# A change to a kernel

A Trainium2 kernel in Tile for eight cores. Each change is traced through the code before it is run; then its result is given, and at the end why.

## The inputs

From the reference program:

~~~python
kernel_name = 'mk_xattn_ffn_d2_seqx_r4_cc5652'
~~~

The reference program's inputs, by name, type and shape, before any split over the cores:

~~~text
x: bfloat16 [8, 512, 256]
ctx_1024: bfloat16 [8, 64, 256]
mask_Bx1x1xS2_ff0: bfloat16 [8, 1, 1, 64]
L0_xattn_wq: bfloat16 [256, 256]
L0_xattn_bq: bfloat16 [256]
L0_xattn_wk: bfloat16 [256, 256]
L0_xattn_bk: bfloat16 [256]
L0_xattn_wv: bfloat16 [256, 256]
L0_xattn_bv: bfloat16 [256]
L0_xattn_wo: bfloat16 [256, 256]
L0_xattn_bo: bfloat16 [256]
L0_ffn_w_router: bfloat16 [256]
L0_ffn_w_block: bfloat16 [256, 256]
L1_xattn_Wq: bfloat16 [256, 256]
L1_xattn_bq: bfloat16 [256]
L1_xattn_Wk: bfloat16 [256, 256]
L1_xattn_bk: bfloat16 [256]
L1_xattn_Wv: bfloat16 [256, 256]
L1_xattn_bv: bfloat16 [256]
L1_xattn_Wo: bfloat16 [256, 256]
L1_xattn_bo: bfloat16 [256]
L1_ffn_gate_w: bfloat16 [8, 256]
L1_ffn_gate_up_proj: bfloat16 [8, 2048, 256]
L1_ffn_down_proj: bfloat16 [8, 256, 1024]
~~~

## The kernel

This version passes the check below.

~~~python
import numpy as np
import ml_dtypes
import concourse.bass as bass
from concourse import mybir
A = mybir.AluOpType
F = mybir.ActivationFunctionType
AX = mybir.AxisListType
f32 = mybir.dt.float32
f16 = mybir.dt.float16
bf16 = mybir.dt.bfloat16
GROUPS = [list(range(8))]
C8 = ("core_a", "core_b", "hbm")
def input_shard_spec():
    return {
        "x": (C8, None, None),
        "ctx_1024": (C8, None, None),
        "mask_Bx1x1xS2_ff0": (C8, None, None, None),
        "L1_ffn_gate_up_proj": (C8, None, None),
        "L1_ffn_down_proj": (C8, None, None),
    }
def _consts():
    p = np.arange(128)[:, None]
    c = np.arange(128)[None, :]
    ident = (p == c).astype(np.float32)
    kmask = 0.25 * (p // 16 == np.arange(8)[None, :])
    m2 = ((p >= 64) == (np.arange(32)[None, :] >= 16)).astype(np.float32)
    ind = np.zeros((128, 8, 128), np.float32)
    for j in range(8):
        ind[:, j, :] = -1.0 * ((p < 48) & (p % 16 == 2 * j + (c >= 64)))
    ones = np.ones((128, 128), np.float32)
    tri = (p < c).astype(np.float32)
    return np.concatenate([ident, kmask, m2, ind.reshape(128, -1), ones, tri], 1).astype(ml_dtypes.bfloat16)
def kernel(tc, ins, outs):
    nc = tc.nc
    out = outs[0]
    cst = nc.inline_tensor(_consts(), name="cst_tab")
    iot = nc.inline_tensor(np.arange(1, 1025, dtype=np.float16)[None, :], name="iota_tab")
    NCST = cst.shape[1]
    with tc.tile_pool(name="wp", bufs=1) as wp, tc.tile_pool(name="sp", bufs=1) as sp, \
            tc.tile_pool(name="tp", bufs=2) as tp, \
            tc.tile_pool(name="ps", bufs=2, space=bass.MemoryType.PSUM) as ps:
        V, S, T, G = nc.vector, nc.scalar, nc.tensor, nc.gpsimd
        def psS(dt=f32, n=1024):
            return ps.tile([128, n], dt, name="psS", tag="S", bufs=2)
        def psA(dt=f32, n=512):
            return ps.tile([128, n], dt, name="psA", tag="a", bufs=3)
        nc.scalar.preload_act_table_set("natural_log_exp_and_others")
        xb = sp.tile([128, 4, 256], bf16, name="xb", tag="xh", bufs=3)
        xsrc = ins["x"].rearrange("b (p j) d -> p (b j) d", p=128)
        nc.sync.dma_start(out=xb[:, 0:2], in_=xsrc[:, 0:2])
        nc.sync.dma_start(out=xb[:, 2:4], in_=xsrc[:, 2:4])
        ck = sp.tile([128, 168], bf16, name="ck")
        nc.scalar.dma_start(out=ck[:], in_=cst[:, 0:168])
        cx = sp.tile([64, 256], bf16, name="cx")
        nc.sync.dma_start(out=cx[:], in_=ins["ctx_1024"].rearrange("b k d -> (b k) d"))
        wraw = [sp.tile([128, 4, 2, 256], bf16, name="wraw0", tag="wr0"), sp.tile([128, 6, 2, 256], bf16, name="wraw1", tag="wr1")]
        wtr = sp.tile([128, 4, 2, 256], bf16, name="wtr", tag="wtr")
        slots = {"L0_xattn_wk": (0, 0), "L0_xattn_wq": (0, 1), "L0_xattn_wv": (0, 2), "L0_xattn_wo": (0, 3), "L0_ffn_w_block": (1, 4),
                 "L1_xattn_Wk": (1, 0), "L1_xattn_Wq": (1, 1), "L1_xattn_Wv": (1, 2), "L1_xattn_Wo": (1, 3)}
        def load_w(name, eng):
            a, b = slots[name]
            t = wraw[a][:, b]
            eng.dma_start(out=t, in_=ins[name].rearrange("(a p) d -> p a d", p=128))
            return t
        def load_col(name, eng):
            t = wp.tile([128, 2], bf16, name="c_" + name)
            eng.dma_start(out=t[:], in_=ins[name].rearrange("(a p) -> p a", p=128))
            return t
        def load_row(name, eng):
            t = wp.tile([128, 256], bf16, name="r_" + name)
            eng.dma_start(out=t[:], in_=ins[name][:].unsqueeze(0).to_broadcast([128, 256]))
            return t
        wk0 = load_w("L0_xattn_wk", nc.scalar)
        wq0 = load_w("L0_xattn_wq", nc.scalar)
        bk0 = load_col("L0_xattn_bk", nc.sync)
        bq0 = load_col("L0_xattn_bq", nc.sync)
        ck2 = sp.tile([128, NCST - 168], bf16, name="ck2")
        nc.scalar.dma_start(out=ck2[:], in_=cst[:, 168:NCST])
        wv0 = load_w("L0_xattn_wv", nc.sync)
        wo0 = load_w("L0_xattn_wo", nc.sync)
        bv0 = load_col("L0_xattn_bv", nc.sync)
        bo0 = load_row("L0_xattn_bo", nc.sync)
        wr = load_row("L0_ffn_w_router", nc.sync)
        wb = load_w("L0_ffn_w_block", nc.sync)
        wk1 = load_w("L1_xattn_Wk", nc.sync)
        wq1 = load_w("L1_xattn_Wq", nc.sync)
        wv1 = load_w("L1_xattn_Wv", nc.sync)
        wo1 = load_w("L1_xattn_Wo", nc.sync)
        bk1 = load_col("L1_xattn_bk", nc.sync)
        bq1 = load_col("L1_xattn_bq", nc.sync)
        bv1 = load_col("L1_xattn_bv", nc.sync)
        bo1 = load_row("L1_xattn_bo", nc.sync)
        gw = sp.tile([8, 256], bf16, name="gw")
        nc.sync.dma_start(out=gw[:], in_=ins["L1_ffn_gate_w"][:, :])
        mk = sp.tile([128, 64], bf16, name="mk")
        nc.sync.dma_start(out=mk[:], in_=ins["mask_Bx1x1xS2_ff0"].rearrange("b o q k -> (b o q) k").to_broadcast([128, 64]))
        identb = ck[:, 0:128]
        kmask = ck[:, 128:136]
        m2 = ck[:, 136:168]
        ind = ck2[:, 0:1024].rearrange("p (j c) -> p j c", j=8)
        ones = ck2[:, 1024:1152]
        tri = ck2[:, 1152:1280]
        iota = sp.tile([128, 1024], f16, name="iota")
        nc.sync.dma_start(out=iota[:], in_=iot[:, :].to_broadcast([128, 1024]))
        eps = sp.tile([128, 1], f32, name="eps")
        V.memset(eps[:], 1e-5)
        ident16 = sp.tile([128, 128], f16, name="ident16")
        S.copy(ident16[:], identb)
        ident32 = sp.tile([128, 128], f32, name="ident32")
        def psW(dt=f32, n=512):
            return ps.tile([128, n], dt, name="psW", tag="w", bufs=1)
        def transpose_w(w, name, eng, psA):
            o = wtr[:, ("wk0", "wq0", "wv0", "wo0").index(name)]
            pt = psA(bf16, 512)
            for k in range(2):
                for a in range(2):
                    T.transpose(pt[:, k * 256 + a * 128:k * 256 + (a + 1) * 128], w[:, a, k * 128:(k + 1) * 128], identb)
            if eng is S:
                S.copy(o.rearrange("p a d -> p (a d)"), pt[:])
            else:
                eng.tensor_copy(o.rearrange("p a d -> p (a d)"), pt[:])
            return o
        def prep_k(L, wkT, bk, psA):
            kbd = wp.tile([128, 2, 8, 64], f16, name="kbd%d" % L)
            pk = psA()
            for hh in range(2):
                for k in range(2):
                    T.matmul(pk[:, hh * 64:hh * 64 + 64], lhsT=wkT[:, k, hh * 128:(hh + 1) * 128], rhs=cT[:, k, 0, :], start=(k == 0), stop=(k == 1))
            for hh in range(2):
                kt = tp.tile([128, 64], f32, name="kt")
                V.tensor_scalar(kt[:], pk[:, hh * 64:hh * 64 + 64], bk[:, hh:hh + 1], None, A.add)
                V.tensor_tensor(kbd[:, hh], kt[:].unsqueeze(1).to_broadcast([128, 8, 64]), kmask.unsqueeze(2).to_broadcast([128, 8, 64]), op=A.mult)
            return kbd
        def prep_v(L, wvT, woT, bv, bo, psA):
            pv = psA()
            for k in range(2):
                T.matmul(pv[:, 0:256], lhsT=cT[:, k].rearrange("p r c -> p (r c)"), rhs=wvT[:, k, :], start=(k == 0), stop=(k == 1))
            vbd = wp.tile([128, 8, 34], f16, name="vbd%d" % L)
            V.tensor_tensor(vbd[:, :, 0:32], pv[:, 0:256].rearrange("p (j c) -> p j c", j=8), m2.unsqueeze(1).to_broadcast([128, 8, 32]), op=A.mult)
            V.tensor_copy(vbd[:, :, 32:34], m2[:, 0:32:16].unsqueeze(1).to_broadcast([128, 8, 2]))
            pb = psA()
            for k in range(2):
                T.matmul(pb[:, 0:256], lhsT=bv[:, k:k + 1].to_broadcast([128, 128]), rhs=woT[:, k, :], start=(k == 0), stop=(k == 1))
            bc = wp.tile([128, 256], f32, name="bc%d" % L)
            V.tensor_tensor(bc[:], pb[:, 0:256], bo[:], op=A.add)
            return vbd, bc
        def stats(x, h, mv):
            for j in (2 * h, 2 * h + 1):
                st = tp.tile([128, 6], f32, name="st", bufs=4)
                V.bn_stats(st[:], x[:, j, :])
                V.bn_aggr(mv[:, j, :], st[:])
        def rstd(mv, rs, nb, a, b):
            S.activation(rs[:, a:b], mv[:, a:b, 1], F.Ln, bias=eps[:])
            r = S.activation(rs[:, a:b], rs[:, a:b], F.Exp, scale=-0.5)
            V.scalar_tensor_tensor(nb[:, a:b], mv[:, a:b, 0], -1.0, rs[:, a:b], A.mult, A.mult)
            return r
        def ln_tiles(name):
            return (sp.tile([128, 4, 2], f32, name="mv" + name), sp.tile([128, 4], f32, name="rs" + name),
                    sp.tile([128, 4], f32, name="nb" + name))
        def apply(o, x, rs, nb, j, eng):
            if eng is S:
                S.activation(o[:, j, :], x[:, j, :], F.Identity, bias=nb[:, j:j + 1], scale=rs[:, j:j + 1])
            else:
                eng.tensor_scalar(o[:, j, :], x[:, j, :], rs[:, j:j + 1], nb[:, j:j + 1], A.mult, A.add)
        def to_T(xn, o, h, eng):
            pt = psA(f16, 512)
            for k in range(2):
                for i in range(2):
                    T.transpose(pt[:, k * 256 + i * 128:k * 256 + (i + 1) * 128], xn[:, 2 * h + i, k * 128:(k + 1) * 128], ident16[:])
            dst = o[:, :, h * 256:(h + 1) * 256]
            if eng is S:
                S.copy(dst, pt[:].rearrange("p (k c) -> p k c", k=2))
            else:
                eng.tensor_copy(dst, pt[:].rearrange("p (k c) -> p k c", k=2))
        def attention(L, x, xn, xT, wqT, bqf, kbd, vbd, woT, indL, mrow, xres, xout, after=None, mid=None):
            mv, rs, nb = ln_tiles("a0") if L == 0 else mv2
            for h in range(2):
                if L == 0:
                    stats(x, h, mv)
                rstd(mv, rs, nb, 2 * h, 2 * h + 2)
                apply(xn, x, rs, nb, 2 * h, V)
                apply(xn, x, rs, nb, 2 * h + 1, S)
            qT = sp.tile([128, 2, 512], f16, name="qT%d" % L, tag="qT", bufs=1)
            for h in range(2):
                to_T(xn, xT, h, V)
            for h in range(2):
                pq = psA()
                for hh in range(2):
                    for k in range(2):
                        T.matmul(pq[:, hh * 256:(hh + 1) * 256], lhsT=wqT[:, k, hh * 128:(hh + 1) * 128], rhs=xT[:, k, h * 256:(h + 1) * 256], start=(k == 0), stop=(k == 1))
                S.activation(qT[:, 0, h * 256:(h + 1) * 256], pq[:, 0:256], F.Identity, bias=bqf[:, 0:1])
                V.tensor_scalar(qT[:, 1, h * 256:(h + 1) * 256], pq[:, 256:512], bqf[:, 1:2], None, A.add)
            if mid is not None:
                mid()
            mT = sp.tile([128, 512], bf16, name="mT%d" % L, tag="mT")
            last = None
            for h in range(2):
                ms = msb[L][h]
                mx = sp.tile([128, 2, 16], f32, name="mx%d%d" % (L, h)) if L else None
                for i in range(2):
                    j = 2 * h + i
                    sc = psS()
                    for hh in range(2):
                        T.matmul(sc[:, hh * 512:(hh + 1) * 512], lhsT=qT[:, hh, j * 128:(j + 1) * 128], rhs=kbd[:, hh].rearrange("p h k -> p (h k)"), start=True, stop=(mrow is None))
                        if mrow is not None:
                            T.matmul(sc[:, hh * 512:(hh + 1) * 512], lhsT=ones, rhs=mrow, start=False, stop=True)
                    red = V.tensor_reduce(mx[:, i, :] if L else ms[:, i, 0:16], sc[:].rearrange("p (h k) -> p h k", h=16), axis=AX.X, op=A.max)
                    if last is not None:
                        tc.add_manual_dep(red.ins, last.ins.name, mybir.DependencyInfo(mybir.DependencyClass.NoSync, mybir.DependencyReason.DATA))
                if L:
                    r1 = sp.tile([128, 2, 16], f32, name="r1%d%d" % (L, h))
                    V.tensor_copy(ms[:, :, 0:16], mx[:])
                    V.tensor_tensor(r1[:], mx[:], ms[:, :, 0:16], op=A.subtract)
                    V.tensor_copy(ms[:, :, 16:32], r1[:])
                    last = V.tensor_tensor(ms[:, :, 32:48], r1[:], ms[:, :, 16:32], op=A.subtract)
                pm = psA(bf16, 512)
                for i in range(2):
                    T.transpose(pm[:, i * 128:(i + 1) * 128], ms[:, i, :], identb)
                S.copy(mT[:, h * 256:(h + 1) * 256], pm[:, 0:256])
            if after is not None:
                after()
            cn = sp.tile([128, 4, 256], f16, name="cn%d" % L, tag="xh", bufs=3)
            cT_ = sp.tile([128, 2, 512], f16, name="cTx%d" % L, tag="cTx", bufs=1)
            pTs = []
            for h in range(2):
                pT = sp.tile([128, 8, 256], f16, name="pT%d%d" % (L, h), tag="pTh", bufs=2)
                pTs.append(pT)
                for hh in range(2):
                    sT = psS()
                    for i in range(4):
                        o = sT[:, i * 256:(i + 1) * 256]
                        T.matmul(o, lhsT=kbd[:, hh, 2 * i:2 * i + 2, :].rearrange("p h k -> p (h k)"), rhs=qT[:, hh, h * 256:(h + 1) * 256], start=True, stop=False)
                        T.matmul(o, lhsT=indL[:, hh * 4 + i, :], rhs=mT[:, h * 256:(h + 1) * 256], start=False, stop=True)
                    S.activation(pT[:, hh * 4:hh * 4 + 4, :].rearrange("p a c -> p (a c)"), sT[:], F.Exp)
            pcs = {}
            for h in range(2):
                for i in range(2):
                    j = 2 * h + i
                    pc = psA()
                    for jp in range(8):
                        T.matmul(pc[:, jp * 34:(jp + 1) * 34], lhsT=pTs[h][:, jp, i * 128:(i + 1) * 128], rhs=vbd[:, jp, :], start=True, stop=True)
                    pcv = pc[:, 0:272].rearrange("p (j c) -> p j c", j=8)
                    rd = tp.tile([128, 8, 2], f32, name="rdn")
                    V.reciprocal(rd[:], pcv[:, :, 32:34])
                    V.tensor_tensor(cn[:, j, :].rearrange("p (j s c) -> p j s c", j=8, s=2), pcv[:, :, 0:32].rearrange("p j (s c) -> p j s c", s=2), rd[:].unsqueeze(3).to_broadcast([128, 8, 2, 16]), op=A.mult)
            for j in range(4):
                pt = psA(f16, 256)
                for k in range(2):
                    T.transpose(pt[:, k * 128:(k + 1) * 128], cn[:, j, k * 128:(k + 1) * 128], ident16[:])
                S.copy(cT_[:, :, j * 128:(j + 1) * 128], pt[:].rearrange("p (k c) -> p k c", k=2))
            for j in range(4):
                po = psA(f32, 256)
                for hh in range(2):
                    T.matmul(po[:], lhsT=cT_[:, hh, j * 128:(j + 1) * 128], rhs=woT[:, hh, :], start=(hh == 0), stop=(hh == 1))
                V.tensor_tensor(xout[:, j, :], po[:], xres[:, j, :], op=A.add)
        pt = psA(bf16, 512)
        for k in range(2):
            T.transpose(pt[:, k * 128:k * 128 + 64], cx[:, k * 128:(k + 1) * 128], identb[0:64, 0:64])
        cT = sp.tile([128, 2, 2, 64], bf16, name="cT")
        V.tensor_copy(cT[:], pt[:].rearrange("p (k c) -> p k c", k=4)[:, 0:2, 0:64].unsqueeze(2).to_broadcast([128, 2, 2, 64]))
        wk0T = transpose_w(wk0, "wk0", S, psA)
        kbd0 = prep_k(0, wk0T, bk0, psA)
        wq0T = transpose_w(wq0, "wq0", S, psA)
        bqf0 = sp.tile([128, 2], f32, name="bqf0")
        bqfi = V.tensor_copy(bqf0[:], bq0[:])
        gur = sp.tile([128, 16, 256], bf16, name="gur", tag="pT", bufs=2)
        dg = nc.gpsimd.dma_start(out=gur[:], in_=ins["L1_ffn_gate_up_proj"].rearrange("e (a p) d -> p (e a) d", p=128))
        dnr = sp.tile([128, 2, 1024], bf16, name="dnr", tag="xf", bufs=5)
        dd_ = nc.gpsimd.dma_start(out=dnr[:], in_=ins["L1_ffn_down_proj"].rearrange("e (a p) d -> p (e a) d", p=128))
        tc.add_manual_dep(dg.ins, bqfi.ins.name, mybir.DependencyInfo(mybir.DependencyClass.Sync, mybir.DependencyReason.DATA))
        tc.add_manual_dep(dd_.ins, bqfi.ins.name, mybir.DependencyInfo(mybir.DependencyClass.Sync, mybir.DependencyReason.DATA))
        bqf1 = sp.tile([128, 2], f32, name="bqf1")
        S.copy(ident32[:], identb)
        msb = []
        for L in range(2):
            msb.append([])
            for h in range(2):
                t = sp.tile([128, 2, 128], bf16, name="ms%d%d" % (L, h))
                G.memset(t[:], 0.0)
                if L:
                    G.memset(t[:, :, 64:67], 1.0)
                msb[-1].append(t)
        xn0 = sp.tile([128, 4, 256], f16, name="xn0", tag="xh", bufs=3)
        xT0 = sp.tile([128, 2, 512], f16, name="xT0", tag="xT", bufs=2)
        xr = sp.tile([128, 4, 256], f32, name="xr0", tag="xf", bufs=5)
        x1 = sp.tile([128, 4, 256], f32, name="x1", tag="xf", bufs=5)
        vb = {}
        class Lazy:
            def __getitem__(self, k):
                return vb["vbd"][k]
        class LazyW:
            def __getitem__(self, k):
                return vb["wo"][k]
        def after0():
            wv0T = transpose_w(wv0, "wv0", V, psA)
            vb["wo"] = transpose_w(wo0, "wo0", V, psA)
            vb["vbd"], bc0 = prep_v(0, wv0T, vb["wo"], bv0, bo0, psA)
            for j in range(4):
                G.tensor_tensor(xr[:, j, :], xb[:, j, :], bc0[:], op=A.add)
        mine = sp.tile([128, 4096], bf16, name="mine", tag="pT", bufs=2)
        mind = sp.tile([128, 2048], bf16, name="mind", tag="xf", bufs=5)
        every = sp.tile([128, 8, 4096], bf16, name="every", tag="every", bufs=1)
        everd = sp.tile([128, 8, 2048], bf16, name="everd")
        def experts():
            for a in range(2):
                for q in range(4):
                    pt = psW(bf16, 512)
                    for i in range(4):
                        T.transpose(pt[:, i * 128:(i + 1) * 128], gur[:, q * 4 + i, a * 128:(a + 1) * 128], identb)
                    nc.any.tensor_copy(mine[:, a * 2048 + q * 512:a * 2048 + (q + 1) * 512], pt[:])
            for q in range(4):
                pt = psW(bf16, 512)
                for i in range(2):
                    for a in range(2):
                        T.transpose(pt[:, i * 256 + a * 128:i * 256 + (a + 1) * 128], dnr[:, a, (q * 2 + i) * 128:(q * 2 + i + 1) * 128], identb)
                nc.any.tensor_copy(mind[:, q * 512:(q + 1) * 512], pt[:])
        after0()
        attention(0, xb, xn0, xT0, wq0T, bqf0, kbd0, Lazy(), LazyW(), ind, None, xr, x1, None, experts)
        wst = sp.tile([128, 6], f32, name="wst")
        wmv = sp.tile([128, 2], f32, name="wmv")
        V.bn_stats(wst[:], wr[:])
        V.bn_aggr(wmv[:], wst[:])
        wrc = sp.tile([128, 256], f32, name="wrc")
        G.tensor_scalar(wrc[:], wr[:], wmv[:, 0:1], None, A.subtract)
        with tc.collective(replica_groups=GROUPS, shared_outs=[every[:], everd[:]], sems=1) as cc:
            (recv,) = cc.sems
            inc = cc.remote_dma_broadcast_einops(every[:], mine[:], remote_sem=recv, repeat="R p f -> S p R f")
            inc += cc.remote_dma_broadcast_einops(everd[:], mind[:], remote_sem=recv, repeat="R p f -> S p R f")
            cc.wait_inc(recv, inc, acquire=[every[:], everd[:]])
        V.tensor_copy(bqf1[:], bq1[:])
        kbd1 = prep_k(1, wk1, bk1, psW)
        vbd1, bc1 = prep_v(1, wv1, wo1, bv1, bo1, psW)
        mf = sp.tile([128, 64], f32, name="mf")
        G.tensor_scalar(mf[:], mk[:], -1e9, None, A.mult)
        mh = sp.tile([128, 3, 64], bf16, name="mh")
        mr = sp.tile([128, 64], f32, name="mr")
        G.tensor_copy(mh[:, 0, :], mf[:])
        G.tensor_tensor(mr[:], mf[:], mh[:, 0, :], op=A.subtract)
        G.tensor_copy(mh[:, 1, :], mr[:])
        G.tensor_tensor(mh[:, 2, :], mr[:], mh[:, 1, :], op=A.subtract)
        def mask_rows(r0, name):
            m = sp.tile([128, 64], bf16, name=name)
            t = sp.tile([128, 3, 64], bf16, name=name + "t")
            for r in range(3):
                G.tensor_tensor(t[:, r, :], mh[:, r, :], identb[:, r0 + r:r0 + r + 1].to_broadcast([128, 64]), op=A.mult)
            G.tensor_tensor(m[:], t[:, 0, :], t[:, 1, :], op=A.add)
            G.tensor_tensor(m[:], m[:], t[:, 2, :], op=A.add)
            return m
        mrow = mask_rows(0, "mrow0")
        mr512 = sp.tile([128, 8, 64], bf16, name="mr512")
        G.tensor_copy(mr512[:], mrow[:].unsqueeze(1).to_broadcast([128, 8, 64]))
        mrow2 = mask_rows(64, "mrow2")
        ind1 = sp.tile([128, 8, 128], bf16, name="ind1")
        for r in range(2):
            G.tensor_tensor(ind1[:, :, r * 64:(r + 1) * 64], ind[:, :, r * 64:(r + 1) * 64], mrow2[:].unsqueeze(1).to_broadcast([128, 8, 64]), op=A.add)
        gst = sp.tile([8, 6], f32, name="gst")
        gmv = sp.tile([8, 2], f32, name="gmv")
        V.bn_stats(gst[:], gw[:])
        V.bn_aggr(gmv[:], gst[:])
        gwc = tp.tile([8, 256], f32, name="gwc", tag="jk", bufs=1)
        V.tensor_scalar(gwc[:], gw[:], gmv[:, 0:1], None, A.subtract)
        pg = psW()
        for k in range(2):
            T.transpose(pg[:, k * 8:k * 8 + 8], gwc[:, k * 128:(k + 1) * 128], ident32[0:8, 0:8])
        gwT = sp.tile([128, 2, 16], f16, name="gwT")
        pgv = pg[:, 0:16].rearrange("p (k c) -> p k c", k=2)
        V.tensor_copy(gwT[:, :, 0:8], pgv)
        V.tensor_tensor(gwT[:, :, 8:16], pgv, gwT[:, :, 0:8], op=A.subtract)
        mv1, rs1, nb1 = ln_tiles("f")
        xn1h = sp.tile([128, 4, 256], f16, name="xn1h", tag="xh", bufs=3)
        raw = sp.tile([128, 4], f32, name="raw")
        for h in range(2):
            stats(x1, h, mv1)
            for j in (2 * h, 2 * h + 1):
                jk = tp.tile([128, 256], f32, name="jk", bufs=1)
                V.scalar_tensor_tensor(jk[:], x1[:, j, :], 1.0, wrc[:], A.mult, A.mult, accum_out=raw[:, j:j + 1])
        last_rs = rstd(mv1, rs1, nb1, 0, 4)
        pre = nc.scalar.preload_act_table_set("gelu_apprx_tanh_and_others")
        tc.add_manual_dep(pre.ins, last_rs.ins.name, mybir.DependencyInfo(mybir.DependencyClass.NoSync, mybir.DependencyReason.DATA))
        scr = sp.tile([128, 4], f32, name="scr")
        V.tensor_tensor(scr[:], raw[:], rs1[:], op=A.mult)
        pbs = psA()
        for j in range(4):
            T.transpose(pbs[:, j * 128:(j + 1) * 128], scr[:, j:j + 1].to_broadcast([128, 128]), ident32[:])
        nscr = sp.tile([128, 4], f32, name="nscr")
        V.tensor_scalar(nscr[:], scr[:], -1.0, None, A.mult)
        for j, eng in enumerate((V, V, G, G)):
            apply(xn1h, x1, rs1, nb1, j, eng)
        xT1 = sp.tile([128, 2, 512], f16, name="xT1", tag="xT", bufs=2)
        rank = sp.tile([128, 4], f32, name="rank")
        for j in range(2):
            jk2 = tp.tile([128, 512], f32, name="jk2", bufs=1)
            V.tensor_scalar(jk2[:], pbs[:], scr[:, j:j + 1], 0.0, A.is_gt, A.add, accum_out=rank[:, j:j + 1])
        for j in range(2, 4):
            jk2 = tp.tile([128, 512], bf16, name="jk3", bufs=1)
            lsign = S.activation(jk2[:], pbs[:], F.Sign, bias=nscr[:, j:j + 1], accum_out=rank[:, j:j + 1])
        sel = sp.tile([128, 4], f32, name="sel")
        V.tensor_scalar(sel[:, 0:2], rank[:, 0:2], 383.5, None, A.is_lt)
        V.tensor_scalar(sel[:, 2:4], rank[:, 2:4], 256.0, None, A.is_lt)
        ns = sp.tile([128, 4], f32, name="ns")
        ca = sp.tile([128, 4], f32, name="ca")
        cb = sp.tile([128, 4], f32, name="cb")
        V.tensor_scalar(ns[:], sel[:], -1.0, 1.0, A.mult, A.add)
        V.tensor_tensor(ca[:], ns[:], rs1[:], op=A.mult)
        V.tensor_scalar(ca[:], ca[:], 1.0, None, A.add)
        V.tensor_tensor(cb[:], ns[:], nb1[:], op=A.mult)
        ges = []
        for h in range(2):
            to_T(xn1h, xT1, h, V)
            ph = psA()
            for i in range(2):
                j = h * 2 + i
                for k in range(2):
                    T.matmul(ph[:, i * 256:(i + 1) * 256], lhsT=xT1[:, k, j * 128:(j + 1) * 128], rhs=wb[:, k, :], start=(k == 0), stop=(k == 1))
            ge = sp.tile([128, 2, 256], f32, name="ge%d" % h)
            last_gelu = S.activation(ge[:].rearrange("p a d -> p (a d)"), ph[:], F.Gelu_apprx_tanh)
            tc.add_manual_dep(last_gelu.ins, lsign.ins.name, mybir.DependencyInfo(mybir.DependencyClass.NoSync, mybir.DependencyReason.DATA))
            ges.append(ge)
        pre = nc.scalar.preload_act_table_set("natural_log_exp_and_others")
        tc.add_manual_dep(pre.ins, last_gelu.ins.name, mybir.DependencyInfo(mybir.DependencyClass.NoSync, mybir.DependencyReason.DATA))
        x1s = sp.tile([128, 4, 256], f32, name="x1s", tag="xf", bufs=5)
        x2 = sp.tile([128, 4, 256], f32, name="x2", tag="xf", bufs=5)
        for j, eng in enumerate((V, G, S, G)):
            apply(x1s, x1, ca, cb, j, eng)
        mv2 = ln_tiles("a1")
        for j in range(4):
            V.scalar_tensor_tensor(x2[:, j, :], ges[j // 2][:, j % 2, :], sel[:, j:j + 1], x1s[:, j, :], A.mult, A.add)
            if j % 2:
                stats(x2, j // 2, mv2[0])
        xr1 = sp.tile([128, 4, 256], f32, name="xr1", tag="xf", bufs=5)
        x3 = sp.tile([128, 4, 256], f32, name="x3", tag="xf", bufs=5)
        xn2 = sp.tile([128, 4, 256], f16, name="xn2", tag="xh", bufs=3)
        xT2 = sp.tile([128, 2, 512], f16, name="xT2", tag="xT", bufs=2)
        def after1():
            for j in range(4):
                G.tensor_tensor(xr1[:, j, :], x2[:, j, :], bc1[:], op=A.add)
        attention(1, x2, xn2, xT2, wq1, bqf1, kbd1, vbd1, wo1, ind1, mr512[:].rearrange("p h k -> p (h k)"), xr1, x3, after1)
        mv3, rs3, nb3 = ln_tiles("g")
        xn3h = sp.tile([128, 4, 256], bf16, name="xn3h", tag="xh", bufs=3)
        lg = sp.tile([128, 4, 8], f32, name="lg")
        top = sp.tile([128, 4, 8], f32, name="top")
        for h in range(2):
            x3T = sp.tile([128, 2, 2, 256], f16, name="x3T", tag="ge%d" % h)
            px = psA()
            for k in range(2):
                for i in range(2):
                    T.transpose(px[:, k * 256 + i * 128:k * 256 + (i + 1) * 128], x3[:, 2 * h + i, k * 128:(k + 1) * 128], ident32[:])
            S.copy(x3T[:, 0].rearrange("p k c -> p (k c)"), px[:])
            V.tensor_tensor(x3T[:, 1].rearrange("p k c -> p (k c)"), px[:], x3T[:, 0].rearrange("p k c -> p (k c)"), op=A.subtract)
            pl = psA()
            for i in range(2):
                n = 0
                for part in range(2):
                    for k in range(2):
                        T.matmul(pl[:, i * 16:(i + 1) * 16], lhsT=x3T[:, part, k, i * 128:(i + 1) * 128], rhs=gwT[:, k, :], start=(n == 0), stop=(n == 3))
                        n += 1
            lgt = tp.tile([128, 2, 16], f32, name="lgt")
            V.tensor_copy(lgt[:], pl[:, 0:32].rearrange("p (a e) -> p a e", a=2))
            V.tensor_tensor(lg[:, 2 * h:2 * h + 2, :], lgt[:, :, 0:8], lgt[:, :, 8:16], op=A.add)
            for j in (2 * h, 2 * h + 1):
                V.max(top[:, j, :], lg[:, j, :])
            stats(x3, h, mv3)
        rstd(mv3, rs3, nb3, 0, 4)
        sl = sp.tile([128, 4, 8], f32, name="sl")
        slb = sp.tile([128, 4, 8], bf16, name="slb")
        e1 = sp.tile([128, 4, 8], f32, name="e1")
        V.tensor_tensor(slb[:], lg[:], top[:, :, 1:2].to_broadcast([128, 4, 8]), op=A.is_ge)
        V.tensor_tensor(sl[:], lg[:], top[:, :, 1:2].to_broadcast([128, 4, 8]), op=A.is_ge)
        pr = psA()
        for j in range(4):
            T.matmul(pr[:, 32:40], lhsT=ones, rhs=slb[:, j, :], start=(j == 0), stop=(j == 3))
        T.matmul(pr[:, 0:32], lhsT=tri, rhs=slb[:].rearrange("p j e -> p (j e)"), start=True, stop=False)
        for j in range(3):
            T.matmul(pr[:, 8 * (j + 1):32], lhsT=ones, rhs=slb[:, j:j + 1, :].to_broadcast([128, 3 - j, 8]), start=False, stop=(j == 2))
        ni = sp.tile([1, 8], mybir.dt.int32, name="ni")
        V.tensor_scalar(ni[:], pr[0:1, 32:40], 1.0, None, A.max)
        rl = sp.tile([128, 4, 8], f32, name="rl")
        V.scalar_tensor_tensor(rl[:], pr[:, 0:32].rearrange("p (j e) -> p j e", j=4), 1.0, sl[:], A.add, A.mult)
        for j, eng in enumerate((S, V, S, V)):
            apply(xn3h, x3, rs3, nb3, j, eng)
        ET = mybir.EngineType
        _, cnt = nc.values_load_multi_w_load_instructions(ni[0:1, 0:8], engines=[ET.PE, ET.DVE, ET.Activation], min_val=1, max_val=512, skip_runtime_bounds_check_because='counts are clamped when they are written')
        sT, sV, s1, s2 = [], [], [], []
        for q in range(2):
            rr = [T.shape_register(q * 4 + i) for i in range(4)]
            T.move_shape(rr, [[(1, cnt[q * 4 + i])] for i in range(4)])
            sT += rr
            rr = [V.shape_register(q * 4 + i) for i in range(4)]
            V.move_shape(rr, [[(1, cnt[q * 4 + i])] for i in range(4)])
            sV += rr
            for k, lst in ((1, s1), (2, s2)):
                rr = [S.shape_register(k * 8 + q * 4 + i) for i in range(4)]
                S.move_shape(rr, [[(1, cnt[q * 4 + i])] + ([(512, 2)] if k == 2 else []) for i in range(4)])
                lst += rr
        dd = sp.tile([128, 4], f32, name="dd")
        V.tensor_tensor(dd[:], top[:, :, 1], top[:, :, 0], op=A.subtract)
        V.tensor_tensor(dd[:], dd[:], rs3[:], op=A.mult)
        w1 = sp.tile([128, 4], f32, name="w1")
        wexp = S.activation(w1[:], dd[:], F.Exp)
        pre = nc.scalar.preload_act_table_set("silu_and_others")
        tc.add_manual_dep(pre.ins, wexp.ins.name, mybir.DependencyInfo(mybir.DependencyClass.NoSync, mybir.DependencyReason.DATA))
        xg = [sp.tile([128, 2, 512], bf16, name="xg%d" % i, tag=t, bufs=1) for i, t in enumerate(("qT", "cTx"))]
        sgt = [sp.tile([128, 2, 512], bf16, name="sg%d" % i, tag="xT", bufs=2) for i in range(2)]
        ust = [sp.tile([128, 2, 512], bf16, name="us%d" % i, tag="ge%d" % i) for i in range(2)]
        actt = [sp.tile([128, 8, 512], bf16, name="act%d" % i, tag="pT", bufs=2) for i in range(2)]
        yl2 = sp.tile([128, 2, 2, 512], bf16, name="yl", tag="wtr")
        yl = [yl2[:, i] for i in range(2)]
        yT = sp.tile([128, 2, 1536], bf16, name="yT", tag="wr1")
        for t in sgt + ust + [yl2]:
            G.memset(t[:], 0.0)
        P = [sp.tile([128, 4, 512], bf16, name="P%d" % i, tag="pTh", bufs=2) for i in range(2)]
        def gather(e):
            p_ = P[e % 2]
            for j in range(4):
                V.tensor_scalar(p_[:, j, :].shape_from_register(sV[e]), iota[:, 0:512].shape_from_register(sV[e]), rl[:, j, e:e + 1], None, A.is_equal)
            px = psS()
            pv = px[:].rearrange("p (k c) -> p k c", k=2)
            for k in range(2):
                for j in range(4):
                    T.matmul(pv[:, k, :].shape_from_register(sT[e]), lhsT=xn3h[:, j, k * 128:(k + 1) * 128], rhs=p_[:, j, :].shape_from_register(sT[e]), start=(j == 0), stop=(j == 3))
            S.activation(xg[e % 2][:].shape_from_register(s2[e]), pv.shape_from_register(s2[e]), F.Copy)
        def gate_up(e, it):
            sg, us = sgt[it // 2 % 2], ust[it // 2 % 2]
            for half, fn, dst in ((0, F.Silu, sg), (1, F.Copy, us)):
                pg = psA()
                for k in range(2):
                    c0 = k * 2048 + half * 1024 + it * 128
                    T.matmul(pg[:].shape_from_register(sT[e]), lhsT=every[:, e, c0:c0 + 128], rhs=xg[e % 2][:, k, :].shape_from_register(sT[e]), start=(k == 0), stop=(k == 1))
                S.activation(dst[:, it % 2, :].shape_from_register(s1[e]), pg[:].shape_from_register(s1[e]), fn)
            if it % 2:
                V.tensor_tensor(actt[e % 2][:, it - 1:it + 1, :], sg[:], us[:], op=A.mult)
        def down(e):
            py = psS()
            pv = py[:].rearrange("p (k c) -> p k c", k=2)
            for k in range(2):
                for it in range(8):
                    T.matmul(pv[:, k, :].shape_from_register(sT[e]), lhsT=everd[:, e, it * 256 + k * 128:it * 256 + (k + 1) * 128], rhs=actt[e % 2][:, it, :].shape_from_register(sT[e]), start=(it == 0), stop=(it == 7))
            S.activation(yl[e % 2].shape_from_register(s2[e]), pv.shape_from_register(s2[e]), F.Copy)
            V.tensor_copy(yT[:, :, bass.ds(offs[e], 512)], yl[e % 2])
        gather(0)
        gather(1)
        for it in range(8):
            gate_up(0, it)
        oi = sp.tile([1, 8], mybir.dt.int32, name="oi")
        o2 = sp.tile([128, 3, 8], f32, name="o2")
        V.memset(o2[:, 0, 0:1], 0.0)
        V.tensor_copy(o2[:, 0, 1:8], pr[:, 32:39])
        for i, d in enumerate((1, 2, 4)):
            a_, b_ = o2[:, i % 2, :], o2[:, (i + 1) % 2, :]
            V.tensor_copy(b_[:, 0:d], a_[:, 0:d])
            V.tensor_tensor(b_[:, d:8], a_[:, d:8], a_[:, 0:8 - d], op=A.add)
        off = o2[:, 1, :]
        V.tensor_scalar(oi[:], off[0:1, :], 1024.0, None, A.min)
        _, offs = nc.values_load_multi_w_load_instructions(oi[0:1, 0:8], engines=[ET.DVE], min_val=0, max_val=1024, skip_runtime_bounds_check_because='counts are clamped when they are written')
        gk = sp.tile([128, 4, 8], f32, name="gk")
        g1 = sp.tile([128, 4, 8], f32, name="g1")
        gs = sp.tile([128, 2, 4], f32, name="gs")
        V.tensor_tensor(gk[:], rl[:], off.unsqueeze(1).to_broadcast([128, 4, 8]), op=A.add)
        V.tensor_tensor(e1[:], lg[:], top[:, :, 0:1].to_broadcast([128, 4, 8]), op=A.is_ge)
        V.tensor_tensor(g1[:], gk[:], e1[:], op=A.mult)
        V.tensor_reduce(gs[:, 0, :], g1[:], axis=AX.X, op=A.add)
        V.tensor_tensor(sl[:], sl[:], e1[:], op=A.subtract)
        V.tensor_tensor(g1[:], gk[:], sl[:], op=A.mult)
        V.tensor_reduce(gs[:, 1, :], g1[:], axis=AX.X, op=A.add)
        V.tensor_scalar(w1[:], w1[:], 1.0, None, A.add)
        V.reciprocal(w1[:], w1[:])
        w2 = sp.tile([128, 4], f32, name="w2")
        V.tensor_scalar(w2[:], w1[:], -1.0, 1.0, A.mult, A.add)
        Pw = [sp.tile([128, 4, 512], f16, name="Pw%d" % i, tag="xf", bufs=5) for i in range(2)]
        PT = [sp.tile([128, 4, 512], f16, name="PT%d" % i, tag="xf", bufs=5) for i in range(2)]
        def combine_weights(i, j):
            q1 = tp.tile([128, 512], f16, name="q1", tag="jk2", bufs=1)
            q2 = tp.tile([128, 512], f16, name="q2", tag="jk3", bufs=1)
            V.tensor_scalar(q1[:], iota[:, i * 512:(i + 1) * 512], gs[:, 0, j:j + 1], w1[:, j:j + 1], A.is_equal, A.mult)
            V.tensor_scalar(q2[:], iota[:, i * 512:(i + 1) * 512], gs[:, 1, j:j + 1], w2[:, j:j + 1], A.is_equal, A.mult)
            G.tensor_tensor(Pw[i][:, j, :], q1[:], q2[:], op=A.add)
        def combine_T(i, c):
            pt = psW(f16, 512)
            for j in range(4):
                T.transpose(pt[:, j * 128:(j + 1) * 128], Pw[i][:, j, c * 128:(c + 1) * 128], ident16[:])
            V.tensor_copy(PT[i][:, c, :], pt[:])
        extra = [lambda i=i, j=j: combine_weights(i, j) for i in range(2) for j in range(4)]
        extra += [lambda i=i, c=c: combine_T(i, c) for i in range(2) for c in range(4)]
        for e in range(8):
            if e + 1 < 8:
                for it in range(2):
                    gate_up(e + 1, it)
            down(e)
            if e + 1 < 8:
                for it in range(2, 8):
                    gate_up(e + 1, it)
            if e + 2 < 8:
                gather(e + 2)
            for f in extra[e * 3:e * 3 + 3]:
                f()
        Y = sp.tile([128, 8, 256], bf16, name="Y", tag="wr0")
        for c in range(0, 8, 2):
            pt = psA(bf16, 512)
            for i in range(2):
                for k in range(2):
                    T.transpose(pt[:, i * 256 + k * 128:i * 256 + (k + 1) * 128], yT[:, k, (c + i) * 128:(c + i + 1) * 128], identb)
            if c % 4:
                S.copy(Y[:, c:c + 2, :], pt[:].rearrange("p (a d) -> p a d", a=2))
            else:
                V.tensor_copy(Y[:, c:c + 2, :], pt[:].rearrange("p (a d) -> p a d", a=2))
        ob = sp.tile([128, 1024], bf16, name="ob", tag="xh", bufs=3)
        for j in range(4):
            po = psA(f32, 256)
            for c in range(8):
                T.matmul(po[:], lhsT=PT[c // 4][:, c % 4, j * 128:(j + 1) * 128], rhs=Y[:, c, :], start=(c == 0), stop=(c == 7))
            V.tensor_tensor(ob[:, j * 256:(j + 1) * 256], po[:], x3[:, j, :], op=A.add)
        fin = sp.tile([128, 8, 1024], bf16, name="fin", tag="every", bufs=1)
        with tc.collective(replica_groups=GROUPS, shared_outs=[fin[:]], sems=1) as cc:
            (recv,) = cc.sems
            inc = cc.remote_dma_broadcast_einops(fin[:], ob[:], remote_sem=recv, repeat="R p f -> S p R f")
            cc.wait_inc(recv, inc, acquire=[fin[:]])
        nc.sync.dma_start(out=out.rearrange("b (p j) d -> p b (j d)", p=128), in_=fin[:])
~~~

## The check

Each version is built for the chip and then run in the instruction-level simulator with its race detector on. The run must end, and the outputs must be finite and agree with the reference within bounds. A version can fail by a data race, a semaphore race, a deadlock, NaN or inf, wrong values, a read of memory that it has not written, or a refusal by the build. The simulator fills memory that was never written with NaN and refuses most reads of bytes that still belong to an earlier tile. Tile gives a tile its slot at its first write; tiles of one tag take their slots in the order in which the code first writes them, while other ready work may be reordered; a deadlock over slots is found when the kernel is built. The race detector takes semaphore waits and drains, with what follows from them, as order. Queue order serves between TensorE's matmuls and transposes, except in the row-tile case below; on another engine it does not order a compute instruction's write after an earlier compute instruction's read, whatever the distance. It also counts as data races, when nothing orders them, two engines on one PSUM bank and 32-partition quadrant, reads included; two matmuls from different row tiles of one tiling mode into one bank and quadrant; and two Pool instructions in which different Q7 cores both read or both write the same 16 partitions, the cores being counted from each operand's start partition. A wait on an engine's compute instruction covers its earlier compute instructions. Most reads of SBUF or PSUM bytes last written under another tensor's name are refused, padding included.

## Change 1, to the kernel above

~~~diff
--- before.py
+++ after.py
@@ -2,6 +2,8 @@
 import ml_dtypes
 import concourse.bass as bass
 from concourse import mybir
+from concourse.libnrt import CoreAddress, logical_to_physical_core_id
+from concourse.replica_groups import get_dma_mask_from_physical
 A = mybir.AluOpType
 F = mybir.ActivationFunctionType
 AX = mybir.AxisListType
@@ -573,7 +575,7 @@
             q2 = tp.tile([128, 512], f16, name="q2", tag="jk3", bufs=1)
             V.tensor_scalar(q1[:], iota[:, i * 512:(i + 1) * 512], gs[:, 0, j:j + 1], w1[:, j:j + 1], A.is_equal, A.mult)
             V.tensor_scalar(q2[:], iota[:, i * 512:(i + 1) * 512], gs[:, 1, j:j + 1], w2[:, j:j + 1], A.is_equal, A.mult)
-            G.tensor_tensor(Pw[i][:, j, :], q1[:], q2[:], op=A.add)
+            V.tensor_tensor(Pw[i][:, j, :], q1[:], q2[:], op=A.add)
         def combine_T(i, c):
             pt = psW(f16, 512)
             for j in range(4):
@@ -609,9 +611,23 @@
             for c in range(8):
                 T.matmul(po[:], lhsT=PT[c // 4][:, c % 4, j * 128:(j + 1) * 128], rhs=Y[:, c, :], start=(c == 0), stop=(c == 7))
             V.tensor_tensor(ob[:, j * 256:(j + 1) * 256], po[:], x3[:, j, :], op=A.add)
-        fin = sp.tile([128, 8, 1024], bf16, name="fin", tag="every", bufs=1)
-        with tc.collective(replica_groups=GROUPS, shared_outs=[fin[:]], sems=1) as cc:
-            (recv,) = cc.sems
-            inc = cc.remote_dma_broadcast_einops(fin[:], ob[:], remote_sem=recv, repeat="R p f -> S p R f")
-            cc.wait_inc(recv, inc, acquire=[fin[:]])
-        nc.sync.dma_start(out=out.rearrange("b (p j) d -> p b (j d)", p=128), in_=fin[:])
+        fin = sp.tile([128, 8, 4, 256], bf16, name="fin", tag="every", bufs=1)
+        def peer(arm, r):
+            node = arm.logical - arm.logical % 8
+            return CoreAddress.from_physical(logical_to_physical_core_id(node + r, arm.node_id_4)), logical_to_physical_core_id(node + r, arm.node_id_4)
+        ov = out.rearrange("b (p j) d -> p b j d", p=128)
+        with tc.collective(replica_groups=GROUPS, shared_outs=[fin[:]], sems=4) as cc:
+            for arm in tc.SwitchCoreId([mybir.EngineType.Pool, mybir.EngineType.SP, mybir.EngineType.Activation]):
+                me = arm.logical % 8
+                if me:
+                    to, phys = peer(arm, 0)
+                    mask = get_dma_mask_from_physical(int(arm) % 128, phys)
+                    for j in range(4):
+                        cc.remote_dma(fin[:, me, j, :], ob[:, j * 256:(j + 1) * 256], remote_sem=cc.sems[j], pid=to.pnc, routing_id=to.rid, dma_engine_mask=mask)
+                else:
+                    nc.scalar.dma_start(out=ov[:, 0], in_=ob[:].rearrange("p (j d) -> p j d", j=4))
+                    cc.wait_entry_barrier(synchronizes=[fin[:]])
+                    inc = sum(bin(get_dma_mask_from_physical(peer(arm, r)[1], int(arm) % 128)).count("1") for r in range(1, 8))
+                    for j in range(4):
+                        cc.wait_inc(cc.sems[j], inc, acquire=[fin[:, :, j, :]])
+                        nc.sync.dma_start(out=ov[:, 1:8, j, :], in_=fin[:, 1:8, j, :])
~~~

### Trace

1. The hunks, in order:
 - Imports: `CoreAddress`, `logical_to_physical_core_id`, `get_dma_mask_from_physical`. No memory is touched.
 - `combine_weights`: the add of `q1` and `q2` into `Pw[i][:, j, :]` moves from Pool to VectorE. Tags `jk2`, `jk3` (tp, bufs=1) and `xf` (bufs=5).
 - Tail: `fin` becomes [128, 8, 4, 256] on tag `every`. The broadcast of `ob` becomes a gather to the core with `me == 0`, with four semaphores and a `SwitchCoreId` on Pool, SP and Activation. The single output DMA becomes one DMA from `ob` and four from `fin`.

2. The moved add. `q1`, `q2` and `Pw[i][:, j, :]` are f16, [128, 512], in SBUF, and all start at partition 0. Can VectorE take them? There is no PSUM operand, and the two SBUF inputs start in one quadrant, so the hang that the Trainium skill describes in "VectorE: DVE Perf Modes" (inputs in different quadrants) does not arise. Each position carries a product or zero, and if tokens' two slots differ at most one term is nonzero. The f16 result is the same either way.

3. Slots around the add. Call (0,0) writes `q1` in the one `jk2` slot and `q2` in the one `jk3` slot, then adds. Call (0,1) writes new tiles there. Is the write after read ordered on one engine? The race detector does not take queue order for it, but the release of each tile depends on its accessors, the VectorE add included, and the next tile takes the slot after that release. The same holds for a middle call (1,0) and the last (1,3). The add precedes the later `q1` write in VectorE's code order, so no cycle is formed. `jk3` was last held by a tile that ScalarE wrote in the `Sign` step, much earlier.

4. `Pw` readers. `combine_T(i, c)` reads `Pw[i][:, j, c*128:...]` for all four j. `extra` lists the eight `combine_weights` first: e=0 takes (0,0),(0,1),(0,2), e=1 takes (0,3),(1,0),(1,1), e=2 takes (1,2),(1,3) and `combine_T(0,0)`, and e=5 takes the last transpose, `combine_T(1,3)`. All columns are written before they are read. The `xf` order of first writes is unchanged: Pw0, Pw1, PT0, PT1, only with another writer engine.

5. `fin` size: 8 × 4 × 256 × 2 = 16384 bytes per partition, equal to the old 8 × 1024 × 2, inside the 65536-byte `every` slot. No space question arises. The earlier tile there is `every`, read by the `gate_up` matmuls up to e=7.

6. Sender side, me=1: `peer(arm, 0)` gives node = logical − 1 and the address of core 0. For j=0 the source is `ob[:, 0:256]`, [128, 256], and the destination is `fin[:, 1, 0, :]`, [128, 256]. For me=7, j=3 they are `ob[:, 768:1024]` and `fin[:, 7, 3, :]`. The byte offset in `fin` is (me·1024 + j·256)·2, so the 28 regions are disjoint. `ob` is fully written by the four VectorE adds, and Tile orders those before a DMA that reads the tile.

7. Can a sender land while core 0 still reads `every` in that slot? Core 0 may be late in `down` or `gate_up(7, ...)`. `fin` is declared in `shared_outs=[fin[:]]`, which is what tells the collective that peers may write it. Core 0 has no send of its own and calls `cc.wait_entry_barrier(synchronizes=[fin[:]])` explicitly. The senders call no such wait. The old collective also sent without an explicit one, through `remote_dma_broadcast_einops`. Does `cc.remote_dma` wait for the peers' ready signals likewise? Its body is not printed. The printed lines show it issued inside the same `tc.collective` with `fin` shared, and show no bypass of entry readiness.

8. Semaphore arithmetic. A sender uses the mask `get_dma_mask_from_physical(int(arm) % 128, phys)`, the arguments being sender and receiver. Core 0 counts `get_dma_mask_from_physical(peer(arm, r)[1], int(arm) % 128)` for r=1..7, again sender then receiver, and sums the set bits. Suppose a mask has m_r bits: semaphore j receives m_1+...+m_7, and `inc` is exactly that sum. Could a partial arrival meet the wait? The "DMA: Bandwidth & Descriptors" page of the Trainium skill warns that in-flight DMAs sharing a semaphore can fill an intermediate count. Here the wait is for the total of all seven on `sems[j]`, so every engine's share must have landed. Chunks j=0 and j=1 have separate semaphores, so chunk 1 cannot fill chunk 0's count. That a remote DMA posts one increment per masked engine is not printed; the count is built consistently on that assumption.

9. Idle semaphores. Cores 1..7 allocate four semaphores and receive nothing on them, since all sends target core 0. Their arms also call no `wait_inc` there. Core 0 waits only for peers that send unconditionally once ready. No cycle is seen: a sender needs core 0's readiness, which follows from core 0's own local work ending, and that work needs only the first collective.

10. Core 0 reads. `ov` is p b j d. `ov[:, 0]` is [128, 4, 256] and `ob` rearranged is [128, 4, 256], with batch 0 being core 0's shard. After `wait_inc(cc.sems[j], ...)`, `fin[:, 1:8, j, :]` is [128, 7, 256], matching `ov[:, 1:8, j, :]`. `fin[:, 0]` is never written remotely, and the DMA skips it, though the acquire names it; no stale byte is read. Each DMA reads one j, which lies within the set acquired. The output regions are disjoint between the five DMAs, and their union is 8 × 4 blocks, the whole of `out`.

11. Engines. The arm uses `nc.scalar` for one DMA and `nc.sync` for four; both engines are in the switch list. The Pool engine is listed too, which can carry the remote sends. Plain bf16 copies without cast are legal from SP and ACT. No PSUM is involved. The last axis has contiguous 512-byte runs: 128 × 7 descriptors plus completion over 16 engines is 56 + 1 each, far below 65,535.

12. Who writes `out` on cores 1..7? After the change, nobody. If each core's copy were compared, seven would be unwritten. The old version wrote the full array on every core, so the copies were redundant. Which copy the check takes is not printed. The branch assembles the complete array on core 0, which is enough if the result is taken there.

13. Weighing: the VectorE move closes by tile releases. Shapes, offsets and counts close. The riskiest new access is the remote write into core 0's `fin` over the old `every`; it rests on `shared_outs=[fin[:]]` with the entry readiness, and the read side on the full `inc` per `sems[j]`. The open points are how `remote_dma` treats readiness and increments, and whether only core 0's output counts. No printed line leads to a failure, so a pass is the forecast, with the unwritten outputs as the main remaining risk.

Verdict before the run: it passes the check (chance of passing: 69 in 100).

### Result

The version passed the check.

## Why change 1 passed

A near version read memory that it had not written, or went out of bounds:

~~~text
concourse.bass_interp.WorkerFailure: Worker process crashed during simulation: 2 (exit code 1), 3 (exit code 1), 4 (exit code 1), 5 (exit code 1), 6 (exit code 1), 7 (exit code 1), 8 (exit code 1)
Worker 2 raised RuntimeError: Attempt to read data for sbuf tensor fin_2084 (id: 203) accessed memory that's potentially conflicting with
- every_210 (line 304, id: 46)
(The other workers' errors are in this exception's `raised`, and on stderr.)
~~~

From that version to this one:

~~~diff
--- before.py
+++ after.py
@@ -616,6 +616,7 @@
             node = arm.logical - arm.logical % 8
             return CoreAddress.from_physical(logical_to_physical_core_id(node + r, arm.node_id_4)), logical_to_physical_core_id(node + r, arm.node_id_4)
+        ov = out.rearrange("b (p j) d -> p b j d", p=128)
         with tc.collective(replica_groups=GROUPS, shared_outs=[fin[:]], sems=4) as cc:
-            for arm in tc.SwitchCoreId([mybir.EngineType.Pool]):
+            for arm in tc.SwitchCoreId([mybir.EngineType.Pool, mybir.EngineType.SP, mybir.EngineType.Activation]):
                 me = arm.logical % 8
                 if me:
@@ -625,10 +626,8 @@
                         cc.remote_dma(fin[:, me, j, :], ob[:, j * 256:(j + 1) * 256], remote_sem=cc.sems[j], pid=to.pnc, routing_id=to.rid, dma_engine_mask=mask)
                 else:
+                    nc.scalar.dma_start(out=ov[:, 0], in_=ob[:].rearrange("p (j d) -> p j d", j=4))
                     cc.wait_entry_barrier(synchronizes=[fin[:]])
                     inc = sum(bin(get_dma_mask_from_physical(peer(arm, r)[1], int(arm) % 128)).count("1") for r in range(1, 8))
                     for j in range(4):
                         cc.wait_inc(cc.sems[j], inc, acquire=[fin[:, :, j, :]])
-        ov = out.rearrange("b (p j) d -> p b j d", p=128)
-        for j in range(4):
-            nc.scalar.dma_start(out=ov[:, 0, j, :], in_=ob[:, j * 256:(j + 1) * 256])
-            nc.sync.dma_start(out=ov[:, 1:8, j, :], in_=fin[:, 1:8, j, :])
+                        nc.sync.dma_start(out=ov[:, 1:8, j, :], in_=fin[:, 1:8, j, :])
~~~

The place most likely to break is the read of `fin` on the seven sending cores. Each of them pushes `ob` to core 0, so no peer writes that core's own `fin`. Its slot on tag `every` still holds the bytes of the tile `every`.

In the near version the four reads `nc.sync.dma_start(out=ov[:, 1:8, j, :], in_=fin[:, 1:8, j, :])` stood after the collective and ran on every core. Workers 2 to 8 crashed; the one error printed, worker 2's, is a read of `fin_2084` where `every_210` had last written. Worker 1 is not listed. It is likely core 0, the only receiver.

The passing version moves each read into the `else` arm, directly after `cc.wait_inc(cc.sems[j], inc, acquire=[fin[:, :, j, :]])`. Only the core with `me == 0` reads `fin`, and only batches 1 to 7, which the seven peers write. Batch 0 comes from `ob`. `wait_inc` by itself holds no engine; the output DMA waits because it reads a buffer named in `acquire=`. The switch now lists SP and Activation, the engines that issue the DMAs in the arm.

The deciding rule comes from the check and the message: most reads of SBUF or PSUM bytes last written under another tensor's name are refused, and this one was. The earlier broadcast filled `fin` on all cores, which made a read everywhere legal.

The trace in hindsight. The forecast was right. Step 10 decided it: core 0 reads exactly `fin[:, 1:8, j, :]`, the part that peers fill. Step 12 completes it by noting that cores 1 to 7 write nothing to `out`, though no step says why a `fin` read there would be refused.



Step 7 rested on the unprinted body of `cc.remote_dma`, and step 8 assumed one increment per engine in the mask. The pass settles for the simulator that readiness and the announced counts agree. It also settles the doubt in step 12: the check accepts seven cores that leave `out` unwritten. Behaviour on a chip was not run.

To carry over. When a broadcast becomes a gather to one core, check that every read of parts of the receive buffer that the core has not written itself sits in the receiver's arm and covers only the parts that peers write, because on the other cores its slot can still hold an earlier tile.
